# A change to a kernel

A Trainium2 kernel in Tile for eight cores. Each change is traced through the code before it is run; then its result is given, and at the end why.

## The inputs

From the reference program:

~~~python
kernel_name = 'mk_adaln_d1_jaxref_r8_39fba8'
~~~

The reference program's inputs, by name, type and shape, before any split over the cores:

~~~text
L0_attn_x: bfloat16 [1, 2048, 128]
L0_attn_W_attn: bfloat16 [128, 384]
L0_attn_b_attn: bfloat16 [384]
L0_attn_W_proj: bfloat16 [128, 128]
L0_attn_b_proj: bfloat16 [128]
L0_ffn_router_w: bfloat16 [8, 128]
L0_ffn_w1: bfloat16 [8, 512, 128]
L0_ffn_w2: bfloat16 [8, 128, 512]
L0_ffn_expert_scale: bfloat16 [8]
L0_c: bfloat16 [1, 128]
L0_wmod: bfloat16 [128, 768]
~~~

## The kernel

This version passes the check below. Lines that stand in the diff are not repeated here, as marked.

~~~python
import numpy as np
import ml_dtypes
import concourse.bass as bass
import concourse.tile as tile
from concourse import mybir
BF = mybir.dt.bfloat16
F16 = mybir.dt.float16
F32 = mybir.dt.float32
I32 = mybir.dt.int32
U32 = mybir.dt.uint32
ALU = mybir.AluOpType
ACT = mybir.ActivationFunctionType
ENG = mybir.EngineType
T = 2048
NT = 256
NB = 16
H = 16
E = 8
FT = 4
EPS = 1e-5
BIG = 30000.0
def input_shard_spec():
    return {}
def _bf(a):
    return np.ascontiguousarray(a).astype(ml_dtypes.bfloat16)
def _tables():
    p = np.arange(128)
    s = np.arange(128)
    mask = np.zeros((8, 128, 128), np.float16)
    for i in range(8):
        for jl in range(16):
            mask[i, (p % 64) == jl, :] = np.where(s > 8 * jl + i, -BIG, 0.0)
    tq = np.ones((8, 3, NT), np.float16)
    for i in range(8):
        tq[i, 1, :] = -(8 * np.arange(NT) + i)
    cst = np.zeros((128, 128 + 64), np.float16)
    cst[:, 0:128] = np.eye(128)
    for jl in range(16):
        for m in range(4):
            cst[(p % 64) == jl, 128 + 16 * m + jl] = 1.0
    sk = np.ones((2, T), np.float16)
    sk[0] = np.arange(T)
    aux = np.zeros((2, 2, 2, 128), np.float32)
    for rp in range(2):
        for half in range(2):
            r = 2 * rp + half
            aux[0, 0, rp, 64 * half + 32] = 2.0 ** (-4 * r)
# ... lines 48 to 59 stand in the diff
    for kb in range(NB):
        ja = max(a, 16 * kb)
        if ja < b:
            segs.append((kb, ja, b - ja))
    out = []
    for sg in segs:
        if out and sum(u[2] for u in out[-1]) + sg[2] <= 128:
            out[-1].append(sg)
        else:
            out.append([sg])
    return out
def kernel(tc, ins, outs):
    nc = tc.nc
    x = ins["L0_attn_x"]
    out = outs[0]
    tmask, ttq, tcst, tsk, taux, tf32 = _tables()
    dMask = nc.inline_tensor(tmask, name="tabMask")
    dTq = nc.inline_tensor(ttq, name="tabTq")
    dCst = nc.inline_tensor(tcst, name="tabCst")
    dSk = nc.inline_tensor(tsk, name="tabSk")
    dAux = nc.inline_tensor(taux, name="tabAux")
    dF32 = nc.inline_tensor(tf32, name="tabF32")
    pid = nc.sync.partition_id()
    TILES = [(0, 128), (128, 192), (192, 256)]
    with (
        tc.sbuf_pool(name="w", bufs=1) as W,
        tc.sbuf_pool(name="pp", bufs=3) as PP,
        tc.sbuf_pool(name="wk", bufs=2) as WK,
        tc.psum_pool(name="ps", bufs=2) as PS,
        tc.psum_pool(name="po", bufs=1) as PO,
        tc.psum_pool(name="pm", bufs=3) as PM,
        nc.allow_non_contiguous_dma(reason="small"),
        nc.allow_low_precision(reason="fp16"),
    ):
        def psm(shape, dt, name):
            return PM.tile(shape, dt, tag="m", name=name)
        xf = x[0]
        xn = W.tile([128, NB, 128], BF, name="xn")
        def load_x(eng, c):
            eng.dma_start(out=xn[:, 4 * c:4 * c + 4, :], in_=xf[512 * c:512 * c + 512, :].rearrange("(b p) c -> p b c", p=128))
        eps0 = W.tile([128, 1], F32, name="eps0")
        nc.vector.memset(eps0[:], 0.0)
        eps1 = W.tile([128, 1], F32, name="eps1")
        nc.scalar.activation(eps1[:], eps0[:], ACT.Exp)
        xo = W.tile([128, 2, 128], BF, name="xo")
        xview = xf.rearrange("(t p i) c -> i p t c", t=2, p=128, i=8)
        load_x(nc.scalar, 0)
        nc.sync.dma_start(out=xo[:], in_=xview[bass.ds(pid, 1)].rearrange("o p t c -> (o p) t c"))
# ... lines 108 to 124 stand in the diff
        mskt = W.tile([128, 128], F16, name="mskt")
        nc.sync.dma_start(out=mskt[:], in_=dMask[bass.ds(pid, 1)].rearrange("o p s -> (o p) s"))
        load_x(nc.sync, 2)
        load_x(nc.sync, 3)
        xo2 = W.tile([64, 2, 128], BF, name="xo2")
        nc.sync.dma_start(out=xo2[:], in_=xf.rearrange("(t u p i) c -> i t p u c", t=2, u=2, p=64, i=8)[bass.ds(pid, 1), 1].rearrange("o p u c -> (o p) u c"))
        auxl = W.tile([35, 2, 2, 128], BF, name="auxl")
        nc.gpsimd.memset(auxl[:], 0.0)
# ... lines 133 to 140 stand in the diff
            nc.gpsimd.tensor_copy(Wqk[:, q, :, :, 0:32], Wa[:, 128 * q:128 * q + 128].rearrange("p (r h c) -> p r h c", r=2, h=2))
        Wp = W.tile([128, 128], BF, name="Wp")
        nc.gpsimd.dma_start(out=Wp[:], in_=ins["L0_attn_W_proj"][:, :])
        bvc = W.tile([128, 1], BF, name="bvc")
        nc.gpsimd.dma_start(out=bvc[:], in_=ins["L0_attn_b_attn"][256:384].rearrange("(c o) -> c o", o=1))
        Vt = W.tile([128, NB, H, 9], F16, name="Vt")
        nc.gpsimd.memset(Vt[:, :, :, 8:9], 1.0)
        bpb = W.tile([128, 128], BF, name="bpb")
        nc.gpsimd.dma_start(out=bpb[:], in_=ins["L0_attn_b_proj"].rearrange("(o c) -> o c", o=1).broadcast_to([128, 128]))
        rw = W.tile([8, 128], BF, name="rw")
        nc.gpsimd.dma_start(out=rw[:], in_=ins["L0_ffn_router_w"][:, :])
        esb = W.tile([128, E], BF, name="esb")
        nc.gpsimd.dma_start(out=esb[:], in_=ins["L0_ffn_expert_scale"].rearrange("(o c) -> o c", o=1).broadcast_to([128, E]))
        w1T = W.tile([128, E, 512], BF, name="w1T")
        w2T = W.tile([128, FT, E, 128], BF, name="w2T")
        nc.sync.dma_start_transpose(out=w1T[:].rearrange("p e f -> p (e f)"), in_=ins["L0_ffn_w1"].rearrange("e f d -> (e f) d"))
        nc.sync.dma_start_transpose(out=w2T[:].rearrange("p t e d -> p t (e d)"), in_=ins["L0_ffn_w2"].rearrange("e d f -> (e d) f"))
        OA = PO.tile([128, 4, 128], F32, name="OA")
        nc.vector.memset(OA[:], 0.0)
        NS = NB + 2
        IDX_O = (0, 5)
        def kidx(kb):
            return 1 + kb if kb < 4 else 2 + kb
        bn = W.tile([128, NS, 6], F32, name="bn")
        sv = {k: W.tile([128, NS], F32, name="sv" + k) for k in ("dd", "mm", "d2", "vv", "mean", "a0", "b0", "c0", "a1", "b1", "rs")}
        ii = W.tile([128, NS], I32, name="svi")
        yi = W.tile([128, NS], I32, name="svy")
        xh = W.tile([128, NS, 128], F16, name="xh")
        def src(b):
            if b in IDX_O:
                return xo[:, IDX_O.index(b), :]
# ... lines 172 to 179 stand in the diff
            yield
            V.tensor_tensor(t["d2"], t["dd"], t["dd"], ALU.mult)
            V.scalar_tensor_tensor(t["mean"], t["dd"], 0.5, bn[:, g, 4], ALU.mult, ALU.add)
            yield
            V.scalar_tensor_tensor(t["vv"], t["d2"], 32.0, t["mm"], ALU.mult, ALU.add)
            yield
            V.tensor_scalar(ii[:, g], t["vv"].bitcast(I32), 1, None, ALU.logical_shift_right)
            yield
            V.tensor_scalar(yi[:, g], ii[:, g], -1.0, float(0x5F3759DF), ALU.mult, ALU.add)
            yield
            y0 = yi[:, g].bitcast(F32)
            V.tensor_tensor(t["a0"], y0, y0, ALU.mult)
            yield
            V.scalar_tensor_tensor(t["b0"], t["a0"], -0.5, t["vv"], ALU.mult, ALU.mult)
            yield
            V.scalar_tensor_tensor(t["c0"], t["b0"], 1.5, y0, ALU.add, ALU.mult)
            yield
            V.tensor_tensor(t["a1"], t["c0"], t["c0"], ALU.mult)
            yield
            q = float(np.sqrt(128.0))
            V.scalar_tensor_tensor(t["b1"], t["a1"], -0.5 * q, t["vv"], ALU.mult, ALU.mult)
            yield
            V.scalar_tensor_tensor(t["rs"], t["b1"], 1.5 * q, t["c0"], ALU.add, ALU.mult)
            yield
        def norm(eng, b):
            eng.tensor_scalar(xh[:, b, :], src(b), sv["mean"][:, b:b + 1], sv["rs"][:, b:b + 1], ALU.subtract, ALU.mult)
        hT = W.tile([128, T], F16, name="hT")
        hTo = W.tile([128, NT], F16, name="hTo")
        KT = W.tile([128, 2, T], F16, name="KT")
        Qt = W.tile([128, 2, 4, NT], F16, name="Qt")
        ec1 = W.tile([128, 1], F32, name="ec1")
        rc = W.tile([128, 1], F32, name="rc")
        sc = W.tile([128, 1], BF, name="sc")
# ... lines 213 to 218 stand in the diff
            nc.tensor.matmul(kp, Wqk[:, 1, rp].rearrange("p h c -> p (h c)"), hT[:, s], start=False, stop=True, skip_group_check=True)
        def vproj(b0, nb, eng):
            vp = psm([128, nb, 128], F32, f"vp{b0}")
            for u in range(nb):
                b = b0 + u
                nc.tensor.matmul(vp[:, u, :], hT[:, 128 * b:128 * b + 128], Wa[:, 256:384], start=True, stop=True)
            ov = Vt[:, b0:b0 + nb, :, 0:8].rearrange("p b h d -> p (b h) d")
            iv = vp[:].rearrange("p b (h d) -> p (b h) d", d=8)
            if eng is nc.scalar:
                nc.scalar.copy(ov, iv)
            else:
                eng.tensor_copy(ov, iv)
        def qaux(qp, rp, t):
            nc.tensor.matmul(qp, auxl[32:35, 1, rp, :], tqt[32:35, 128 * t:128 * t + 128], start=True, stop=False)
        def qmain(qp, rp, t):
# ... lines 234 to 320 stand in the diff
                qaux(qp[:, rp, :], rp, 1)
# ... lines 322 to 335 stand in the diff
        xrA = W.tile([128, 128], F32, name="xrA")
        xrB = W.tile([64, 2, 128], F32, name="xrB")
        w2g = W.tile([128, FT, E, 128], BF, name="w2g")
        rwT = W.tile([128, 8], F32, name="rwT")
        id32 = W.tile([128, 128], F32, name="id32")
        def prep_steps():
            scb = W.tile([128, 128], BF, name="scb")
            nc.vector.tensor_copy(scb[:], sc[:].to_broadcast([128, 128]))
            nc.gpsimd.tensor_copy(id32[:], id16)
            idb = W.tile([8, 8], BF, name="idb")
            nc.vector.tensor_copy(idb[:], cst[0:8, 0:8])
            bvb = W.tile([128, 128], F16, name="bvb")
            nc.vector.tensor_copy(bvb[:], bvc[:].to_broadcast([128, 128]))
            yield 1
            gp = psm([128, 2, 128], F32, "gp")
            nc.tensor.matmul(gp[:, 0, :], scb[:], wm[:, 256:384], start=True, stop=True)
            nc.tensor.matmul(gp[:, 1, :], scb[:], wm[:, 640:768], start=True, stop=True)
            gs = W.tile([128, 2, 128], F32, name="gs")
            nc.vector.tensor_copy(gs[:], gp[:])
            g1 = W.tile([128, 2, 128], F32, name="g1")
            nc.gpsimd.tensor_scalar(g1[:], gs[:], 0.0, 2.0, ALU.is_ge, ALU.mult)
            nc.gpsimd.tensor_scalar(g1[:], g1[:], -1.0, None, ALU.add)
            g2 = W.tile([128, 2, 128], F32, name="g2")
            nc.gpsimd.tensor_tensor(g2[:], gs[:], g1[:], ALU.mult)
            nc.gpsimd.tensor_scalar(g2[:], g2[:], 0.25, None, ALU.max)
            nc.gpsimd.tensor_tensor(gg[:], g2[:], g1[:], ALU.mult)
            nc.gpsimd.tensor_tensor(Wpg[:], Wp[:], gg[:, 0, :], ALU.mult)
            yield 1
            rwp = psm([128, 8], BF, "rwp")
            nc.tensor.transpose(rwp[:], rw[:], idb[:])
            nc.vector.tensor_copy(rwT[:], rwp[:])
            bpp = psm([128, 128], F32, "bpp")
            nc.tensor.matmul(bpp[:], bvb[:], Wp[:], start=True, stop=True)
            bt = W.tile([128, 128], F32, name="bt")
            nc.vector.tensor_tensor(bt[:], bpp[:], bpb[:], ALU.add)
            nc.gpsimd.tensor_tensor(bt[:], bt[:], gg[:, 0, :], ALU.mult)
            nc.gpsimd.tensor_tensor(xrA[:], xo[:, 0, :], bt[:], ALU.add)
            nc.gpsimd.tensor_tensor(xrB[:], xo2[:], bt[0:64, :].unsqueeze(1).to_broadcast([64, 2, 128]), ALU.add)
            nc.gpsimd.tensor_tensor(w2g[:].rearrange("p t e d -> p (t e) d"), w2T[:].rearrange("p t e d -> p (t e) d"),
                                    gg[:, 1, :].unsqueeze(1).to_broadcast([128, FT * E, 128]), ALU.mult)
            yield 1
        everyA = W.tile([128, 8, 128], BF, name="everyA")
        everyB = W.tile([64, 8, 2, 128], BF, name="everyB")
        mineA = W.tile([128, 128], BF, name="mineA")
        mineB = W.tile([64, 2, 128], BF, name="mineB")
        def qk(hs):
            task, rp = hs["task"], hs["rp"]
            S = PS.tile([128, 2, 512], F32, tag="s", name="S")
            hs["S"] = S
            off = 0
            for si, (kb, ja, nn) in enumerate(task["segs"]):
                jd = ja - 16 * kb
                for half in range(2):
                    pr = slice(64 * half, 64 * half + 64)
                    nc.tensor.matmul(S[:, half, off:off + 4 * nn], KT[pr, rp, 128 * kb:128 * kb + 128], Qt[pr, rp, :, ja:ja + nn],
                                     start=(si == 0), stop=(jd >= 16), skip_group_check=True)
                if jd < 16:
                    w = 16 - jd
                    for half in range(2):
                        pr = slice(64 * half, 64 * half + 64)
                        nc.tensor.matmul(S[:, half, off:off + 4 * nn].rearrange("p (m j) -> p m j", m=4)[:, :, 0:w], mskt[pr, :], oneh[pr, :, jd:16],
                                         start=False, stop=True, skip_group_check=True)
                off += 4 * nn
            task["tot"] = off
        def ex(hs):
            task, rp = hs["task"], hs["rp"]
            if rp == 0:
                task["P"] = PP.tile([128, 4, 512], BF, tag="p", name="P")
            n = task["tot"]
            nc.scalar.activation(task["P"][:, 2 * rp:2 * rp + 2, 0:n], hs["S"][:, :, 0:n], ACT.Exp)
        def av(task):
            off = 0
            O, a = task["O"], task["a"]
            for (kb, ja, nn) in task["segs"]:
                for m in range(4):
                    for r in range(4):
                        nc.tensor.matmul(O[32 * r:32 * r + 9, m, ja - a:ja - a + nn], Vt[:, kb, 4 * r + m, :], task["P"][:, r, off + m * nn:off + m * nn + nn],
                                         start=(task["first"] and kb == task["segs"][0][0] and m == 0),
                                         stop=(task["last"] and kb == task["segs"][-1][0] and m == 3), skip_group_check=True)
                off += 4 * nn
        def tasks_of(k):
            a, b = TILES[k]
            lst = bank_tasks(a, b)
            O = OA
            return [dict(segs=s, O=O, a=a, tile=k, first=(i == 0), last=(i == len(lst) - 1)) for i, s in enumerate(lst)]
        lock = []
        def post_steps(k, final=False):
            a, b = TILES[k]
            n = b - a
            nm = f"t{k}"
            V = nc.vector
            xr = xrA[:] if k == 0 else xrB[:, k - 1, :]
            mine = mineA[:] if k == 0 else mineB[:, k - 1, :]
            Os = W.tile([128, 4, n], F32, name=nm + "Os")
            if final:
                V.tensor_copy(Os[:, 0:2, :], OA[:, 0:2, 0:n])
# ... lines 432 to 438 stand in the diff
            rec = W.tile([n, 4, 4], F32, name=nm + "rec")
# ... lines 440 to 446 stand in the diff
            V.tensor_copy(yT[:], yp[:])
            yield 1
            ap_ = psm([n, 128], F32, nm + "ap")
            nc.tensor.matmul(ap_[:], yT[:], Wpg[:], start=True, stop=True)
            x1 = W.tile([n, 128], F32, name=nm + "x1")
            V.tensor_tensor(x1[:], ap_[:], xr, ALU.add)
            b6 = W.tile([n, 6], F32, name=nm + "b6")
            V.bn_stats(b6[:], x1[:])
            mv = W.tile([n, 2], F32, name=nm + "mv")
            V.bn_aggr(mv[:], b6[:])
            v2 = W.tile([n, 1], F32, name=nm + "v2")
            V.tensor_scalar(v2[:], mv[:, 1:2], EPS, None, ALU.add)
            yield 1
            ii = W.tile([n, 1], I32, name=nm + "ni")
            V.tensor_scalar(ii[:], v2[:].bitcast(I32), 1, None, ALU.logical_shift_right)
            yi = W.tile([n, 1], I32, name=nm + "ny")
            V.tensor_scalar(yi[:], ii[:], -1.0, float(0x5F3759DF), ALU.mult, ALU.add)
            y_ = yi[:].bitcast(F32)
            for it in range(2):
                t1 = W.tile([n, 1], F32, name=nm + f"na{it}")
                V.tensor_tensor(t1[:], y_, y_, ALU.mult)
                t2 = W.tile([n, 1], F32, name=nm + f"nb{it}")
                V.scalar_tensor_tensor(t2[:], t1[:], -0.5, v2[:], ALU.mult, ALU.mult)
                yield 1
                y2 = W.tile([n, 1], F32, name=nm + f"nc{it}")
                V.scalar_tensor_tensor(y2[:], t2[:], 1.5, y_, ALU.add, ALU.mult)
# ... lines 473 to 479 stand in the diff
            hF = W.tile([128, n], F32, name=nm + "hF")
            V.tensor_scalar(hB[:], hp[:], ca1[:, 1:2], mod[:, 3:4], ALU.mult, ALU.add)
            if final:
# ... lines 483 to 515 stand in the diff
                        na = mine
# ... lines 517 to 586 stand in the diff
        halves = [dict(task=t, rp=rp) for t in seq for rp in range(2)]
        streams = []
        def start(gen, slot):
            streams.append([gen, slot])
        def bgstep(slot):
            for st in list(streams):
                if st[1] <= slot:
                    try:
                        st[1] = slot + next(st[0])
# ... lines 596 to 606 stand in the diff
                    qk(halves[i + 2])
                if hs["rp"] == 1:
                    t = hs["task"]
                    av(t)
                    if t["last"] and t["tile"] < 2:
                        start(post_steps(t["tile"]), i)
                bgstep(i)
            i = len(halves)
            start(post_steps(2, final=True), i)
            while streams:
                bgstep(i)
                i += 1
        with tc.collective(replica_groups=[list(range(8))], shared_outs=[everyA[:], everyB[:]], sems=2) as cc:
            ra, rb = cc.sems
            ia = cc.remote_dma_broadcast_einops(everyA[:], mineA[:], remote_sem=ra, repeat="R p f -> S p R f")
            ib = cc.remote_dma_broadcast_einops(everyB[:], mineB[:], remote_sem=rb, repeat="R p t f -> S p R t f")
            cc.wait_inc(ra, ia, acquire=[everyA[:]])
            cc.wait_inc(rb, ib, acquire=[everyB[:]])
        nc.sync.dma_start(out=out[0, 0:1024, :].rearrange("(p i) c -> p i c", i=8), in_=everyA[:])
        for u in range(2):
            (nc.scalar if u else nc.sync).dma_start(out=out[0, 1024 + 512 * u:1536 + 512 * u, :].rearrange("(p i) c -> p i c", i=8), in_=everyB[:, :, u, :])
~~~

## The check

Each version is built for the chip and then run in the instruction-level simulator with its race detector on. The run must end, and the outputs must be finite and agree with the reference within bounds. A version can fail by a data race, a semaphore race, a deadlock, NaN or inf, wrong values, a read of memory that it has not written, or a refusal by the build. The simulator fills memory that was never written with NaN and refuses most reads of bytes that still belong to an earlier tile. Tile gives a tile its slot at its first write; tiles of one tag take their slots in the order in which the code first writes them, while other ready work may be reordered; a deadlock over slots is found when the kernel is built.

## Change 1, to the kernel above

~~~diff
--- before.py
+++ after.py
@@ -48,12 +48,16 @@
             aux[0, 1, rp, 64 * half + 33] = 2.0 ** (-4 * r)
             aux[1, 0, rp, 64 * half + 32] = 1.0
             aux[1, 1, rp, 64 * half + 33] = 1.0
-    f32 = np.zeros((128, 12), np.float32)
+    f32 = np.zeros((128, 20), np.float32)
     for m in range(4):
         q = p % 64
         f32[(q < 32) & (q // 8 == m), m] = 8 ** -0.5
         f32[(q == 32) | (q == 33), m] = 2.0 ** (-(m + 1))
     f32[:, 4:12] = np.arange(8)
+    for rp in range(2):
+        for c in range(4):
+            for half in range(2):
+                f32[64 * half + 32, 12 + 4 * rp + c] = 512 * c * 2.0 ** (-4 * (2 * rp + half))
     return mask, tq, cst, sk, _bf(aux), f32
 def bank_tasks(a, b):
     segs = []
@@ -108,17 +112,17 @@
         cT = W.tile([128, 1], BF, name="cT")
         nc.scalar.dma_start(out=cT[:], in_=ins["L0_c"].rearrange("o c -> c o"))
         wm = W.tile([128, 768], BF, name="wm")
-        nc.scalar.dma_start(out=wm[:], in_=ins["L0_wmod"][:, :])
+        nc.sync.dma_start(out=wm[:], in_=ins["L0_wmod"][:, :])
         Wa = W.tile([128, 384], BF, name="Wa")
-        nc.scalar.dma_start(out=Wa[:], in_=ins["L0_attn_W_attn"][:, :])
+        nc.gpsimd.dma_start(out=Wa[:], in_=ins["L0_attn_W_attn"][:, :])
         cst = W.tile([128, 192], F16, name="cst")
         nc.gpsimd.dma_start(out=cst[:], in_=dCst[:, :])
         id16 = cst[:, 0:128]
         oneh = cst[:, 128:192].rearrange("p (m j) -> p m j", m=4)
         tqt = W.tile([35, NT], F16, name="tqt")
         nc.sync.dma_start(out=tqt[32:35, :], in_=dTq[bass.ds(pid, 1)].rearrange("o r j -> (o r) j"))
-        cf = W.tile([128, 12], F32, name="cf")
-        nc.scalar.dma_start(out=cf[:], in_=dF32[:, :])
+        cf = W.tile([128, 20], F32, name="cf")
+        nc.sync.dma_start(out=cf[:], in_=dF32[:, :])
         hm = cf[:, 0:4]
         io8 = cf[:, 4:12]
         load_x(nc.sync, 1)
@@ -133,8 +137,8 @@
         nc.gpsimd.dma_start(out=auxl[32:34], in_=dAux[:, :, :, :].rearrange("q k r m -> k q r m"))
         nc.gpsimd.dma_start(out=auxl[34:35, 1].rearrange("o r (h c) -> o r h c", h=2)[:, :, :, 0:32],
                             in_=ins["L0_attn_b_attn"][0:128].rearrange("(o r h c) -> o r h c", o=1, r=2, h=2))
-        skt = W.tile([34, T], F16, name="skt")
-        nc.gpsimd.dma_start(out=skt[32:34, :], in_=dSk[:, :])
+        skt = W.tile([34, 512], F16, name="skt")
+        nc.gpsimd.dma_start(out=skt[32:34, :], in_=dSk[:, 0:512])
         Wqk = W.tile([128, 2, 2, 2, 64], BF, name="Wqk")
         nc.gpsimd.memset(Wqk[:], 0.0)
         for q in range(2):
@@ -172,8 +176,7 @@
             return xn[:, b - 1 if b < 5 else b - 2, :]
         def bstat(b):
             nc.vector.bn_stats(bn[:, b, :], src(b))
-        def stats_ops(g):
-            V = nc.vector
+        def stats_ops(g, V):
             t = {k: v[:, g] for k, v in sv.items()}
             V.tensor_tensor(t["dd"], bn[:, g, 1], bn[:, g, 4], ALU.subtract)
             V.scalar_tensor_tensor(t["mm"], bn[:, g, 2], 128 * EPS, bn[:, g, 5], ALU.add, ALU.add)
@@ -213,6 +216,7 @@
         ec = W.tile([128, 1], F32, name="ec")
         mod = W.tile([128, 6], F32, name="mod")
         ca1 = W.tile([128, 2], F32, name="ca1")
+        so2 = []
         def kaux(kp, rp, s):
             nc.tensor.matmul(kp, auxl[32:34, 0, rp, :], skt[32:34, s], start=True, stop=False, skip_group_check=True)
         def kmain(kp, rp, s):
@@ -234,87 +238,106 @@
             nc.tensor.matmul(qp, Wqk[:, 0, rp].rearrange("p h c -> p (h c)"), hTo[:, 128 * t:128 * t + 128], start=False, stop=True)
         def qevac(qp, rp, t):
             nc.vector.tensor_tensor(Qt[:, rp, :, 128 * t:128 * t + 128], qp.unsqueeze(1).to_broadcast([128, 4, 128]), hm.unsqueeze(2).to_broadcast([128, 4, 128]), ALU.mult)
+        auxT = W.tile([128, 2, 512], F32, name="auxT")
+        kcs = cf[:, 12:20]
+        V = nc.vector
         with tc.manual_schedule(engines={ENG.PE, ENG.Activation, ENG.DVE}):
             nc.scalar.activation(ec[:], cT[:], ACT.Exp, scale=-1.0)
             for b in (1, 2, 3, 4):
                 bstat(b)
-            nc.vector.tensor_scalar(ec1[:], ec[:], 1.0, None, ALU.add)
+            V.tensor_scalar(ec1[:], ec[:], 1.0, None, ALU.add)
+            V.reciprocal(rc[:], ec1[:])
             bstat(0)
-            nc.vector.reciprocal(rc[:], ec1[:])
-            so = stats_ops(slice(0, 5))
-            next(so)
-            nc.vector.tensor_tensor(sc[:], rc[:], cT[:], ALU.mult)
-            next(so)
-            qp = PS.tile([128, 2, 2, 128], F32, tag="s", name="qp")
+            V.tensor_tensor(sc[:], rc[:], cT[:], ALU.mult)
+            so = stats_ops(slice(0, 5), V)
+            qp = PM.tile([128, 2, 1, 128], F32, tag="m", name="qp")
             kp0 = PS.tile([128, 2, 512], F32, tag="s", name="kp0")
             mp = psm([128, 8], F32, "mp")
             for k in (0, 1, 3, 4):
                 nc.tensor.matmul(mp[:, k:k + 1], wm[:, 128 * k:128 * k + 128], sc[:], start=True, stop=True)
             kaux(kp0[:, 0, :], 0, slice(0, 512))
             kaux(kp0[:, 1, :], 1, slice(0, 512))
+            nc.scalar.copy(auxT[:], kp0[:])
+            for rp in range(2):
+                qaux(qp[:, rp, 0, :], rp, 0)
+            for _ in range(6):
+                next(so)
+            V.tensor_copy(mod[:, 0:2], mp[:, 0:2])
             next(so)
+            V.tensor_copy(mod[:, 3:5], mp[:, 3:5])
             next(so)
+            V.tensor_scalar(ca1[:, 0:1], mod[:, 1:2], 1.0, None, ALU.add)
             next(so)
-            nc.vector.tensor_copy(mod[:, 0:2], mp[:, 0:2])
-            next(so)
-            nc.vector.tensor_copy(mod[:, 3:5], mp[:, 3:5])
-            next(so)
-            nc.vector.tensor_scalar(ca1[:, 0:1], mod[:, 1:2], 1.0, None, ALU.add)
-            next(so)
-            nc.vector.tensor_scalar(ca1[:, 1:2], mod[:, 4:5], 1.0, None, ALU.add)
+            V.tensor_scalar(ca1[:, 1:2], mod[:, 4:5], 1.0, None, ALU.add)
             for _ in so:
                 pass
             for b in (0, 1, 2, 3, 4):
-                norm(nc.vector, b)
+                norm(V, b)
             otp = psm([128, NT], F16, "otp")
             tp = psm([128, 512], F16, "tp0")
             nc.tensor.transpose(otp[:, 0:128], xh[:, 0, :], id16)
             nc.scalar.activation(hTo[:, 0:128], otp[:, 0:128], ACT.Identity, scale=ca1[:, 0:1], bias=mod[:, 0:1])
-            for u in range(4):
+            for u in range(2):
                 nc.tensor.transpose(tp[:, 128 * u:128 * u + 128], xh[:, 1 + u, :], id16)
-                if u == 1:
-                    for rp in range(2):
-                        qaux(qp[:, rp, 0, :], rp, 0)
-                        qmain(qp[:, rp, 0, :], rp, 0)
-                    nc.scalar.activation(hT[:, 0:256], tp[:, 0:256], ACT.Identity, scale=ca1[:, 0:1], bias=mod[:, 0:1])
+            nc.scalar.activation(hT[:, 0:256], tp[:, 0:256], ACT.Identity, scale=ca1[:, 0:1], bias=mod[:, 0:1])
+            for rp in range(2):
+                qmain(qp[:, rp, 0, :], rp, 0)
+            bstat(6)
+            bstat(7)
             qevac(qp[:, 0, 0, :], 0, 0)
-            nc.scalar.activation(hT[:, 256:512], tp[:, 256:512], ACT.Identity, scale=ca1[:, 0:1], bias=mod[:, 0:1])
             kmain(kp0[:, 0, 0:256], 0, slice(0, 256))
             kmain(kp0[:, 1, 0:256], 1, slice(0, 256))
             nc.scalar.copy(KT[:, 0, 0:256], kp0[:, 0, 0:256])
             qevac(qp[:, 1, 0, :], 1, 0)
             nc.scalar.copy(KT[:, 1, 0:256], kp0[:, 1, 0:256])
+            for u in range(2, 4):
+                nc.tensor.transpose(tp[:, 128 * u:128 * u + 128], xh[:, 1 + u, :], id16)
+            V.tensor_scalar(hT[:, 256:512], tp[:, 256:512], ca1[:, 0:1], mod[:, 0:1], ALU.mult, ALU.add)
+            for b in (8, 9, 5):
+                bstat(b)
+            so2.append(stats_ops(slice(5, 10), V))
+            for _ in range(5):
+                next(so2[0])
+        def startup_rest():
+            next(so2[0])
             kmain(kp0[:, 0, 256:512], 0, slice(256, 512))
             kmain(kp0[:, 1, 256:512], 1, slice(256, 512))
-            nc.vector.tensor_copy(KT[:, :, 256:512], kp0[:, :, 256:512])
-            vproj(0, 4, nc.vector)
+            next(so2[0])
+            V.tensor_copy(KT[:, 0, 256:512], kp0[:, 0, 256:512])
+            next(so2[0])
+            V.tensor_copy(KT[:, 1, 256:512], kp0[:, 1, 256:512])
+            next(so2[0])
+            vproj(0, 4, V)
+            for _ in so2[0]:
+                pass
         def kv_steps(c):
             tp = psm([128, 512], F16, f"tp{c}")
             for u in range(4):
                 nc.tensor.transpose(tp[:, 128 * u:128 * u + 128], xh[:, kidx(4 * c + u), :], id16)
             s = slice(512 * c, 512 * c + 512)
             nc.vector.tensor_scalar(hT[:, s], tp[:], ca1[:, 0:1], mod[:, 0:1], ALU.mult, ALU.add)
-            yield 2
+            yield 1
             for rp in range(2):
                 kp = psm([128, 512], F32, f"kp{c}{rp}")
-                kaux(kp[:], rp, s)
-                kmain(kp[:], rp, s)
-                nc.vector.tensor_copy(KT[:, rp, s], kp[:])
-                yield 1
-            vproj(4 * c, 4, nc.vector)
+                nc.tensor.matmul(kp[:], Wqk[:, 1, rp].rearrange("p h c -> p (h c)"), hT[:, s], start=True, stop=True)
+                V.scalar_tensor_tensor(KT[:, rp, s], kp[:], kcs[:, 4 * rp + c:4 * rp + c + 1], auxT[:, rp, :], ALU.add, ALU.add)
+                if rp == 1:
+                    yield 1
+            vproj(4 * c, 4, V)
             yield 1
         def early_steps():
-            for b in range(5, 10):
-                bstat(b)
-            for _ in stats_ops(slice(5, 10)):
-                pass
             for b in (6, 7, 8, 9, 5):
-                norm(nc.gpsimd if b == 9 else nc.vector, b)
-            yield 3
+                norm(V, b)
+            yield 1
             yield from kv_steps(1)
             otp = psm([128, 128], F16, "otp1")
             nc.tensor.transpose(otp[:], xh[:, 5, :], id16)
-            nc.vector.tensor_scalar(hTo[:, 128:256], otp[:], ca1[:, 0:1], mod[:, 0:1], ALU.mult, ALU.add)
+            V.tensor_scalar(hTo[:, 128:256], otp[:], ca1[:, 0:1], mod[:, 0:1], ALU.mult, ALU.add)
+            for b in range(10, NS):
+                bstat(b)
+            so3 = stats_ops(slice(10, NS), V)
+            next(so3)
+            next(so3)
             yield 1
             qp = psm([128, 2, 128], F32, "qp1")
             for rp in range(2):
@@ -322,14 +345,16 @@
                 qmain(qp[:, rp, :], rp, 1)
             for rp in range(2):
                 qevac(qp[:, rp, :], rp, 1)
+                next(so3)
+            yield 1
+            for _ in so3:
+                pass
+            yield 1
             for b in range(10, NS):
-                bstat(b)
-            for _ in stats_ops(slice(10, NS)):
-                pass
-            for b in range(10, NS):
-                norm(nc.gpsimd if b % 4 == 3 else nc.vector, b)
+                norm(nc.gpsimd if b % 4 == 3 else V, b)
+            yield 2
+            yield from kv_steps(2)
             yield 4
-            yield from kv_steps(2)
             yield from kv_steps(3)
         gg = W.tile([128, 2, 128], F32, name="gg")
         Wpg = W.tile([128, 128], F16, name="Wpg")
@@ -432,7 +457,7 @@
                 nc.scalar.copy(Os[:, 2:4, :], OA[:, 2:4, 0:n])
             else:
                 V.tensor_copy(Os[:], OA[:, :, 0:n])
-            yield 2
+            yield 1
             OT = psm([n, 4, 4, 32], F32, nm + "OT")
             for m in range(4):
                 nc.tensor.transpose(OT[:, m, :, :].rearrange("p r c -> p (r c)"), Os[:, m, :], id32[:])
@@ -440,7 +465,7 @@
             V.reciprocal(rec[:], OT[:, :, :, 8])
             Y = W.tile([n, 4, 4, 8], F16, name=nm + "Y")
             V.tensor_tensor(Y[:].rearrange("p r m d -> p m r d"), OT[:, :, :, 0:8], rec[:].unsqueeze(3).to_broadcast([n, 4, 4, 8]), ALU.mult)
-            yield 2
+            yield 1
             yp = psm([128, n], F16, nm + "yp")
             nc.tensor.transpose(yp[:], Y[:].rearrange("p r m d -> p (r m d)"), cst[0:n, 0:n])
             yT = W.tile([128, n], F16, name=nm + "yT")
@@ -473,7 +498,7 @@
                 y_ = y2[:]
             xq = W.tile([n, 128], F32, name=nm + "xq")
             V.tensor_scalar(xq[:], x1[:], mv[:, 0:1], y_, ALU.subtract, ALU.mult)
-            yield 2
+            yield 1
             hp = psm([128, n], F32, nm + "hp")
             nc.tensor.transpose(hp[:], xq[:], id32[0:n, 0:n])
             hB = W.tile([128, n], BF, name=nm + "hB")
@@ -483,33 +508,75 @@
                 nc.scalar.activation(hF[:], hp[:], ACT.Identity, scale=ca1[:, 1:2], bias=mod[:, 3:4])
             else:
                 V.tensor_scalar(hF[:], hp[:], ca1[:, 1:2], mod[:, 3:4], ALU.mult, ALU.add)
-            yield 2
+            yield 1
             ge = 512 // (4 * n)
             NG = E // ge
-            st = {"acc": x1[:], "z": {}, "hh": {}}
-            def zmm(g):
-                z = PS.tile([128, 512], F32, tag="s", name=nm + "z") if final else psm([128, 512], F32, nm + "z")
+            st = {"acc": x1[:], "z": {}, "zt": {}, "th": {}, "hh": {}, "y": {}}
+            R = {}
+            def router1():
+                lp = psm([n, 8], F32, nm + "lp")
+                nc.tensor.matmul(lp[:], hF[:], rwT[:], start=True, stop=True)
+                L = W.tile([n, 8], F32, name=nm + "L")
+                V.tensor_copy(L[:], lp[:])
+                m8 = W.tile([n, 8], F32, name=nm + "m8")
+                V.max(m8[:], L[:])
+                nm1 = W.tile([n, 1], F32, name=nm + "nm1")
+                V.tensor_scalar(nm1[:], m8[:, 0:1], -1.0, None, ALU.mult)
+                ix = W.tile([n, 8], U32, name=nm + "ix")
+                V.max_index(ix[:], m8[:], L[:])
+                ixf = W.tile([n, 2], F32, name=nm + "ixf")
+                V.tensor_copy(ixf[:], ix[:, 0:2])
+                R.update(m8=m8, nm1=nm1, ixf=ixf)
+            def router2a():
+                R["ee"] = W.tile([n, 8], F32, name=nm + "ee")
+                R["Z"] = W.tile([n, 1], F32, name=nm + "Z")
+                nc.scalar.activation(R["ee"][:], R["m8"][:], ACT.Exp, bias=R["nm1"][:], accum_out=R["Z"][:])
+            def router2():
+                rz = W.tile([n, 1], F32, name=nm + "rz")
+                V.reciprocal(rz[:], R["Z"][:])
+                R["de"] = W.tile([n, 1], F32, name=nm + "de")
+                V.tensor_scalar(R["de"][:], R["ee"][:, 1:2], 1.0, rz[:], ALU.subtract, ALU.mult)
+            def router3a():
+                R["eg"] = W.tile([n, 1], F32, name=nm + "eg")
+                nc.scalar.activation(R["eg"][:], R["de"][:], ACT.Exp)
+            def router3():
+                eg, ixf = R["eg"], R["ixf"]
+                eg1 = W.tile([n, 1], F32, name=nm + "eg1")
+                V.tensor_scalar(eg1[:], eg[:], 1.0, None, ALU.add)
+                tw = W.tile([n, 2], F32, name=nm + "tw")
+                V.reciprocal(tw[:, 0:1], eg1[:])
+                V.tensor_tensor(tw[:, 1:2], tw[:, 0:1], eg[:], ALU.mult)
+                c1 = W.tile([n, 8], F32, name=nm + "c1")
+                V.tensor_scalar(c1[:], io8[0:n], ixf[:, 0:1], tw[:, 0:1], ALU.is_equal, ALU.mult)
+                c2 = W.tile([n, 8], F32, name=nm + "c2")
+                V.tensor_scalar(c2[:], io8[0:n], ixf[:, 1:2], tw[:, 1:2], ALU.is_equal, ALU.mult)
+                c3 = W.tile([n, 8], F32, name=nm + "c3")
+                V.tensor_tensor(c3[:], c1[:], c2[:], ALU.add)
+                cb = W.tile([n, 8], F32, name=nm + "cb")
+                V.scalar_tensor_tensor(cb[:], c3[:], 0.5, esb[0:n], ALU.mult, ALU.mult)
+                R["cb"] = cb
+            def hhx(g):
+                th = WK.tile([128, 512], BF, tag="th", name=nm + "th")
+                nc.scalar.activation(th[:], st["z"][g], ACT.Tanh, scale=0.5)
+                st["th"][g] = th
+            def hhv(g):
+                hh = WK.tile([128, ge, FT, n], BF, tag="hh", name=nm + "hh")
+                V.scalar_tensor_tensor(hh[:].rearrange("p g f t -> p (g f t)"), st["th"][g][:], 1.0, st["z"][g], ALU.add, ALU.mult)
+                st["hh"][g] = hh
+            def zmm(g, z):
                 st["z"][g] = z
-                zz = z[:].rearrange("p (g f t) -> p g f t", g=ge, f=FT)
+                zz = z.rearrange("p (g f t) -> p g f t", g=ge, f=FT)
                 for q in range(ge):
                     for f in range(FT):
                         nc.tensor.matmul(zz[:, q, f, :], w1T[:, ge * g + q, 128 * f:128 * f + 128], hB[:], start=True, stop=True)
-            def act(g):
-                z = st["z"][g]
-                th = WK.tile([128, 512], BF, tag="th", name=nm + "th")
-                nc.scalar.activation(th[:], z[:], ACT.Tanh, scale=0.5)
-                hh = WK.tile([128, ge, FT, n], BF, tag="hh", name=nm + "hh")
-                V.scalar_tensor_tensor(hh[:].rearrange("p g f t -> p (g f t)"), th[:], 1.0, z[:], ALU.add, ALU.mult)
-                st["hh"][g] = hh
-            def ymm(g):
+            def ymm(g, y):
                 hh = st["hh"][g]
-                if final:
-                    y = psm([n, ge, 128], F32, nm + "y")[:]
-                else:
-                    y = st["z"][g][0:n, 0:128 * ge].rearrange("p (g c) -> p g c", g=ge)
                 for q in range(ge):
                     for f in range(FT):
                         nc.tensor.matmul(y[:, q, :], hh[:, q, f, :], w2g[:, f, ge * g + q, :], start=(f == 0), stop=(f == FT - 1))
+                st["y"][g] = y
+            def accs(g):
+                y = st["y"][g]
                 for q in range(ge):
                     e = ge * g + q
                     if e == E - 1:
@@ -517,70 +584,64 @@
                     else:
                         na_t = W.tile([n, 128], F32, name=nm + f"acc{e}")
                         na = na_t[:]
-                    V.scalar_tensor_tensor(na, y[:, q, :], cb[:, e:e + 1], st["acc"], ALU.mult, ALU.add)
+                    V.scalar_tensor_tensor(na, y[:, q, :], R["cb"][:, e:e + 1], st["acc"], ALU.mult, ALU.add)
                     st["acc"] = na
-            lp = psm([n, 8], F32, nm + "lp")
             if final:
-                zmm(0)
-            nc.tensor.matmul(lp[:], hF[:], rwT[:], start=True, stop=True)
-            if final:
-                zmm(1)
-                act(0)
-            L = W.tile([n, 8], F32, name=nm + "L")
-            V.tensor_copy(L[:], lp[:])
-            m8 = W.tile([n, 8], F32, name=nm + "m8")
-            V.max(m8[:], L[:])
-            nm1 = W.tile([n, 1], F32, name=nm + "nm1")
-            V.tensor_scalar(nm1[:], m8[:, 0:1], -1.0, None, ALU.mult)
-            ix = W.tile([n, 8], U32, name=nm + "ix")
-            V.max_index(ix[:], m8[:], L[:])
-            ixf = W.tile([n, 2], F32, name=nm + "ixf")
-            V.tensor_copy(ixf[:], ix[:, 0:2])
-            yield 2
-            ee = W.tile([n, 8], F32, name=nm + "ee")
-            Z = W.tile([n, 1], F32, name=nm + "Z")
-            nc.scalar.activation(ee[:], m8[:], ACT.Exp, bias=nm1[:], accum_out=Z[:])
-            rz = W.tile([n, 1], F32, name=nm + "rz")
-            V.reciprocal(rz[:], Z[:])
-            de = W.tile([n, 1], F32, name=nm + "de")
-            V.tensor_scalar(de[:], ee[:, 1:2], 1.0, rz[:], ALU.subtract, ALU.mult)
-            yield 2
-            eg = W.tile([n, 1], F32, name=nm + "eg")
-            nc.scalar.activation(eg[:], de[:], ACT.Exp)
-            if final:
-                act(1)
-            eg1 = W.tile([n, 1], F32, name=nm + "eg1")
-            V.tensor_scalar(eg1[:], eg[:], 1.0, None, ALU.add)
-            tw = W.tile([n, 2], F32, name=nm + "tw")
-            V.reciprocal(tw[:, 0:1], eg1[:])
-            V.tensor_tensor(tw[:, 1:2], tw[:, 0:1], eg[:], ALU.mult)
-            c1 = W.tile([n, 8], F32, name=nm + "c1")
-            V.tensor_scalar(c1[:], io8[0:n], ixf[:, 0:1], tw[:, 0:1], ALU.is_equal, ALU.mult)
-            c2 = W.tile([n, 8], F32, name=nm + "c2")
-            V.tensor_scalar(c2[:], io8[0:n], ixf[:, 1:2], tw[:, 1:2], ALU.is_equal, ALU.mult)
-            c3 = W.tile([n, 8], F32, name=nm + "c3")
-            V.tensor_tensor(c3[:], c1[:], c2[:], ALU.add)
-            cb = W.tile([n, 8], F32, name=nm + "cb")
-            V.scalar_tensor_tensor(cb[:], c3[:], 0.5, esb[0:n], ALU.mult, ALU.mult)
-            if final:
-                for g in range(NG):
-                    ymm(g)
+                za = PS.tile([128, 2, 512], F32, tag="s", name=nm + "za")
+                zmm(0, za[:, 0, :])
+                router1()
+                zmm(1, za[:, 1, :])
+                zb = PS.tile([128, 2, 512], F32, tag="s", name=nm + "zb")
+                zmm(2, zb[:, 0, :])
+                zmm(3, zb[:, 1, :])
+                hhx(0)
+                router2a()
+                hhv(0)
+                hhx(1)
+                router2()
+                router3a()
+                hhv(1)
+                hhx(2)
+                router3()
+                for g in range(4):
+                    y = psm([n, ge, 128], F32, nm + "y")
+                    ymm(g, y[:])
                     if g + 2 < NG:
-                        zmm(g + 2)
-                        act(g + 2)
+                        hhv(g + 2)
+                        if g == 0:
+                            hhx(3)
+                    accs(g)
                 yield 1
                 return
+            slots = {0: [router1], 1: [router2a, router2], 3: [router3a, router3]}
+            t0 = 0
+            for g in range(NG):
+                slots.setdefault(t0, []).append((zmm, g))
+                slots.setdefault(t0 + 1, []).insert(0, (hhx, g))
+                slots.setdefault(t0 + 3, []).insert(0, (ymm, g))
+                t0 += 2 if g % 2 else 2
             while lock and lock[0] != k:
                 yield 1
             lock.append(k)
-            slots = {}
-            for g in range(NG):
-                slots.setdefault(2 * g, []).append((zmm, g))
-                slots.setdefault(2 * g + 2, []).insert(0, (act, g))
-                slots.setdefault(2 * g + 3, []).insert(0, (ymm, g))
             for t in range(max(slots) + 1):
-                for f, g in slots.get(t, []):
-                    f(g)
+                for it in slots.get(t, []):
+                    if callable(it):
+                        it()
+                        continue
+                    f, g = it
+                    if f is zmm:
+                        z = psm([128, 512], F32, nm + "z")
+                        st["zt"][g] = z
+                        zmm(g, z[:])
+                    elif f is hhx:
+                        hhx(g)
+                        hhv(g)
+                    else:
+                        ymm(g, st["zt"][g][0:n, 0:128 * ge].rearrange("p (g c) -> p g c", g=ge))
+                        if "cb" in R:
+                            for gg_ in sorted(st["y"]):
+                                accs(gg_)
+                            st["y"].clear()
                 yield 1
             lock.pop()
         seq = tasks_of(0) + tasks_of(1) + tasks_of(2)
@@ -596,11 +657,11 @@
                     except StopIteration:
                         streams.remove(st)
         start(early_steps(), 0)
-        start(prep_steps(), 1)
+        start(prep_steps(), 6)
         with tc.manual_schedule(engines={ENG.PE, ENG.Activation, ENG.DVE}):
             qk(halves[0])
             qk(halves[1])
-            pend = None
+            startup_rest()
             for i, hs in enumerate(halves):
                 ex(hs)
                 if i + 2 < len(halves):
~~~

### Trace

1. Hunks in order.
- `f32`/`cf` grow to 20 columns; columns 12 to 19 hold key offsets.
- The loads of `wm`, `Wa` and `cf` move to other queues.
- `skt` shrinks to 512 columns.
- `stats_ops` takes an engine; `so2` is a list.
- Startup: `qp` moves from PS tag "s" to PM tag "m" and becomes [128,2,1,128]; `kp0` stays in tag "s". `auxT` copies the aux part of `kp0`. Both `qaux` calls come before both `qmain` calls. The second half of `kp0`, and `vproj(0, 4, V)`, move into `startup_rest()`.
- `kv_steps`: `kaux` is replaced by `kcs` plus `auxT`.
- `early_steps`: statistics are spread out.
- `post_steps`: the router is split into functions, with new MLP slots; `final` uses `za`, `zb` in tag "s".
- Main: `prep_steps` starts at slot 6; `startup_rest()` is called after `qk(halves[0])` and `qk(halves[1])`.

2. Key offsets. Row 64·half+32 of K receives position × 2^(-4r), r = 2rp+half. The new column 12+4rp+c holds 512·c·2^(-4r) in that row, and `auxT` holds positions 0..511. For c=3, local column 10: 1536+10 = 1546, scaled alike. `kcs = cf[:, 12:20]` indexed by `4 * rp + c` matches. Row 33 is constant and comes whole from `auxT`. Correct.

3. `skt` reads: `kaux` remains only for `slice(0, 512)`, the full width of the new tile. `kv_steps` no longer reads it. In bounds.

4. `auxT` order: `nc.scalar.copy(auxT[:], kp0[:])` follows both `kaux` calls and precedes every `kmain`. Tile tracks read-then-write on `kp0`, so `kmain` waits for the copy. `kmain` then has its bits set from `kaux` in the same bank; each rp has its own 2 KiB bank, so neither start clears the other.

5. Generators. `stats_ops` yields at least after mm, mean, vv, ii, yi, a0, b0, c0, a1, b1, rs: 11. `so2`: 5 next calls, then 4 more, then drained. `so3`: 2+2, then drained. `so`: 6+2, plus one more, then drained. No StopIteration.

6. `qp` accumulation. New order on PE: `qaux(qp[:, 0, 0, :])` with `start=True`, `qaux(qp[:, 1, 0, :])` with `start=True`, later `qmain` for rp 0 and 1 with `start=False`. The tile is 2·128·4 = 1024 bytes, one bank, all four quadrants. Does the second start harm the first? The Trainium skill's PSUM page states that a first matmul clears the written bits of the whole 2 KiB bank on its quadrants. So rp 0's bits are clear when `qmain` for rp 0 comes, and it overwrites the aux part: the query bias and position rows for rp 0 are lost. The old code ran qaux, qmain per rp in turn, so this was not so. This is a value fault (or a group-check refusal, since `qaux` has no `skip_group_check`; the printed lines do not settle whether such a check exists here).

7. PM slots at startup: `mp`, then `qp`, then `otp` take three slots; `tp0` needs a fourth and takes that of `mp`, whose last readers (`mod[:, 0:2]`, `mod[:, 3:5]`) stand earlier on DVE and depend on earlier PE work. That closes.

8. PS slots. `PS` has bufs=2, each tile [128,2,512] F32, two banks: 4 banks, with 1 for `OA` and 3 for PM, 8 in all, so there is no spare. First writes of tag "s" in code order: `kp0` (by `kaux`) takes slot 0. In the main part, `qk(halves[0])` first writes S0, slot 1. `qk(halves[1])` first writes S1, the third tile, and needs slot 0 back.

9. When is `kp0` released? Its last accessors are in `startup_rest()`: `kmain(kp0[:, 0, 256:512], ...)`, `kmain(kp0[:, 1, 256:512], ...)` and the two DVE copies to `KT[:, rp, 256:512]`. The call order is `qk(halves[0])`, `qk(halves[1])`, `startup_rest()`.

10. Could S1 instead take slot 1? S0's release needs `ex(halves[0])`, which comes in the loop after `startup_rest()`, and the activation engine could run it as soon as S0 is ready. But slots are then given by whichever becomes free first. `ex(halves[0])` needs S0 only, and runs on Activation, whose queue holds nothing between that depends on S1. So can S1 follow S0 in slot 1?

11. On data alone yes: PE waits at `qk(halves[1])`, Activation runs `ex` of half 0, S0 is released, and S1 takes slot 1. Step 9 alone is therefore not a cycle if the allocator takes any free slot. Next, `startup_rest` runs and frees `kp0`; `qk(halves[2])` then takes slot 0. This holds if the scheduler may place `ex` ahead across engines; under a fixed per-engine order it may, as the engines have separate streams. If slots are instead handed out in rotation, S1 waits for `kp0` and PE is stuck. The printed code does not say; Tile's notion of a free pool favours the first reading. The deadlock suspicion is weakened.

12. PM slots in the MLP of tile 0: ge=1, NG=8. z0 is made at slot 0, z1 at 2, z2 at 4. `ymm` 0 at slot 3 runs before `router3` in the same list, so "cb" is absent and z0 stays held until slot 5, where accs of 0 and 1 run. At slot 4 three z tiles fill PM. Another stream writing a PM tile between slots 4 and 5 would block PE before `ymm(1)` and close a cycle. Who could? `kv_steps` and `prep_steps` are likely over by then: tile 0 has 8 kb segments packed into at least 5 tasks, so `post_steps(0)` starts at half 9 or later, and its MLP about a dozen slots after. `post_steps(1)` could begin in that span, but its `OT` would have to fall exactly there. Possible, not shown.

13. `final`: `za`, `zb` each take one of two slots after all halves' `ex`. `hhv(g + 2)` follows `hhx(2)`, and `hhx(3)` is issued at g=0 before `hhv(3)` at g=1. `R["cb"]` is written by `router3` before accs. Closed.

14. Weighing. Step 6 is certain on every schedule: unless a group check refuses the second start first, rp 0 queries of block 0 lose their bias and distance terms, so attention of the first 128 own rows is finite but wrong. The slot cycles of steps 11 and 12 depend on how slots are handed out and on slot timing, and would be met earlier, at the build. The forecast is wrong values, with a build-time deadlock as the main rival.

Verdict before the run: it gives wrong values (chance of passing: 5 in 100).

### Result

The version deadlocked.

~~~text
concourse.bass_interp.DeadlockException: Deadlock detected!
Tile t2OT_1644 (needed by I-1645, InstMatmult from kernel.py::463) is waiting for a slot of tag 'm' of pool 'pm' (bufs=3); all of that tag's slots are held by t1z_1541, t1z_1596, t1z_1635.
If the tiles on a line above must be live at the same time, raise bufs= for their tag or give some of them another tag.
Core 0, ins I-1646, InstMatmult from kernel.py::463 deadlocked waiting for instruction I-1645, InstMatmult from kernel.py::463 to start in instruction I-1646
Core 0, ins I-1647, InstMatmult from kernel.py::463 deadlocked waiting for instruction I-1646, InstMatmult from kernel.py::463 to start in instruction I-1647
Core 0, ins I-1650, InstReciprocal from kernel.py::465 deadlocked waiting for instruction I-1645, InstMatmult from kernel.py::463 to complete in instruction I-1650
Core 0, ins I-1650, InstReciprocal from kernel.py::465 deadlocked waiting for instruction I-1647, InstMatmult from kernel.py::463 to complete in instruction I-1650
Core 0, ins I-1650, InstReciprocal from kernel.py::465 deadlocked waiting for instruction I-1648, InstMatmult 
~~~

## Trying a fix

Step 12's cycle, one tile later: `t1z_1541`, `t1z_1596` and `t1z_1635` are groups 0 to 2; `t2OT_1644` is tile 2's `OT`, written between slots 4 and 5. Running `router3a` and `router3` at slot 2 lets `accs(0)` free group 0 at slot 3. Step 6's `qp` order is mended too.

~~~diff
--- before.py
+++ after.py
@@ -259,6 +259,4 @@
             kaux(kp0[:, 1, :], 1, slice(0, 512))
             nc.scalar.copy(auxT[:], kp0[:])
-            for rp in range(2):
-                qaux(qp[:, rp, 0, :], rp, 0)
             for _ in range(6):
                 next(so)
@@ -282,4 +280,5 @@
             nc.scalar.activation(hT[:, 0:256], tp[:, 0:256], ACT.Identity, scale=ca1[:, 0:1], bias=mod[:, 0:1])
             for rp in range(2):
+                qaux(qp[:, rp, 0, :], rp, 0)
                 qmain(qp[:, rp, 0, :], rp, 0)
             bstat(6)
@@ -614,5 +613,5 @@
                 yield 1
                 return
-            slots = {0: [router1], 1: [router2a, router2], 3: [router3a, router3]}
+            slots = {0: [router1], 1: [router2a, router2], 2: [router3a, router3]}
             t0 = 0
             for g in range(NG):
~~~

With `cb` ready at slot 2, each z tile is freed three slots after its first write, so at most two of three "m" slots stay held across a yield, and `OT` finds the third. At startup `qp` now follows `mp`, `otp` and `tp0` and takes the slot of `mp`, whose readers precede the norms. Each `qp` group closes before the next start. A later fault in a part not reached before remains the risk. Chance of passing: 82 in 100.

The patched version passed the check.

The pass confirms that, with `router3` at slot 2, the build finds a slot for every "m" tile; the patched version was not run on a chip. The patch cures the fault, and tile 0 shares the same `slots` line. The `qaux` move was never tested alone, so step 6 remains a reading of the code, and it gives up the change's early `qaux` calls at startup.

## Why change 1 failed

The rule comes from the three slots of tag "m" and the code order that `tc.manual_schedule` keeps on PE, Activation and DVE: a tile held across a `yield` leaves its slot only through a reader issued later, so other generators may not need that slot before then if that reader has to wait, through its engine's order or its data, for their write. Before the change `cb` was computed before the lock was taken, so each `ymm` could be followed in its own slot by its accumulation, and two z tiles at most stayed held.

The change put the router in the same list. At slot 3 the insertions at the front place `ymm` 0 ahead of `router3`, so `if "cb" in R` is false and the first `accs` moves to slot 5, past the third z at slot 4. On DVE that `accs` then stands behind the reciprocal that waits for `OT`. With `router3` at slot 2 the test is true when `ymm` 0 runs.

On a chip. The build stops while the instructions are being ordered, so no program exists and nothing reaches a chip.

The trace in hindsight. Step 12 found the three held z tiles and the deferred `accs`, then dropped them with "Possible, not shown". It asked whether `post_steps(1)` meets tile 0, and did not try `post_steps(2)` against tile 1. Its "about a dozen slots" before the MLP is false: the change turns the four `yield 2` ahead of the router into `yield 1`, which leaves eight slots.

The count was available. Packing gives 6, 6 and 8 tasks, so 40 halves. `post_steps(0)` starts at i=11 and runs slots 0 to 17 at i=19 to 36. The lock passes to `post_steps(1)` at i=37, so its slot 4 falls at i=41. `start(post_steps(2, final=True), i)` comes at i=40, which puts its `OT` at i=41, behind that slot in `streams`. The pair that step 12 tested does miss: tile 1's `OT` at i=24 follows tile 0's slot 5.

Step 6's second `start=True`, clearing rp 0's bits, is a sound reading by the bank rule. Step 14 forecast it ahead of the slot cycles, although such a cycle, as it says itself, is met earlier, at the build. The build stopped before any values were compared, and the patched version restores the old pairing of `qaux` and `qmain`, so no run shows that fault by itself. Step 11's doubt about `kp0` is answered: the patched version keeps that order and passes.

To carry over. When background generators share one pool tag under a fixed engine order, tabulate which step of each live generator falls in the same slot, the final one included. Check that no held tile's last reader has to wait, through its engine's order or its data, for the next first write of that tag that needs its slot.
